# A change to a kernel

A Trainium2 kernel in raw Bass for eight cores. Each change is traced through the code before it is run; then its result is given, and at the end why.

## The inputs

From the reference program:

~~~python
kernel_name = 'mk_recurrent_d1_jaxref_2048_693f77'
~~~

The reference program's inputs, by name, type and shape, before any split over the cores:

~~~text
L0_attn_u: float32 [8, 2048, 2048]
L0_attn_W_in: float32 [10272, 2048]
L0_attn_W_out: float32 [2048, 4096]
L0_ffn_w1: float32 [8192, 2048]
L0_ffn_b1: float32 [8192]
L0_ffn_ln_g: float32 [8192]
L0_ffn_ln_b: float32 [8192]
L0_ffn_w2: float32 [2048, 8192]
L0_ffn_b2: float32 [2048]
~~~

## The kernel

This version passes the check below. Parts that the changes do not touch are left out, as marked.

~~~python
import numpy as np
from contextlib import ExitStack
import concourse.bass as bass
import concourse.mybir as mybir
from concourse.bass_utils import run_bass_kernel_spmd
F32 = mybir.dt.float32
BF16 = mybir.dt.bfloat16
F8 = mybir.dt.float8e4
AF = mybir.ActivationFunctionType
ALU = mybir.AluOpType
AX = mybir.AxisListType
MAGIC = 12582912.0
SC_ATT = 0.08838834764831845
NEG_HALF = -0.5
EPS = 1e-5
T, D, DI = 2048, 2048, 8192
NT, ND = 16, 16
# ... lines 18 to 20 left out
def build_nc():
    nc = bass.Bass("TRN2", target_bir_lowering=False)
    ctx = ExitStack()
    def inp(name, shape, dtype=F32):
        return nc.dram_tensor(name, shape, dtype, kind="ExternalInput").ap()
    def scr(name, shape, dtype):
        return nc.dram_tensor(name, shape, dtype, kind="Internal").ap()
    x_h = inp("x", [T, D])
    wv_h = inp("wv", [128, ND * 1024])
    wkq_h = inp("wkq", [10, 128, ND * 512])
    wout_h = inp("woutT", [4096, D])
    w1_h = inp("w1T", [D, DI])
    w2_h = inp("w2T", [DI, D])
    b1_h = inp("b1", [1, DI])
    g2_h = inp("lng", [1, DI])
    bb2_h = inp("lnb", [1, DI])
    b2_h = inp("b2", [1, D])
    cos_h = inp("cosT", [128, T])
    sin_h = inp("sinT", [128, T])
    tri_h = inp("trimask", [128, 1024])
    id_h = inp("ident", [128, 128])
    y_h = nc.dram_tensor("y", [T, D], F32, kind="ExternalOutput").ap()
    xq1_sc = scr("xq1_sc", [NT, 128, D], BF16)
    q_sc = scr("q_sc", [NKV, 128, NT, 4, 128], BF16)
    at_sc = scr("at_sc", [NT, 128, 4096], BF16)
    s_sc = scr("s_sc", [NT, 128, D], BF16)
    h_sc = scr("h_sc", [NT, 128, DI], F32)
    xq2_sc = scr("xq2_sc", [NT, 128, DI], BF16)
    w1t_sc = scr("w1t_sc", [8, 128, ND * 1024], F8)
# ... lines 50 to 57 stand in the diff
            sems[name] = ctx.enter_context(nc.semaphore(name))
        return sems[name]
    def sb(stack, name, shape, dtype, **kw):
        return stack.enter_context(nc.sbuf_tensor(name, shape, dtype, **kw))
    def pst(stack, name, shape, dtype):
        return stack.enter_context(nc.psum_tensor(name, shape, dtype))
    cpool = sb(ctx, "cpool", [128, 4], F32)
    nc.const_aps.register(F32, SC_ATT, cpool[:, 0:1])
    nc.const_aps.register(F32, NEG_HALF, cpool[:, 1:2])
# ... lines 67 to 72 stand in the diff
    c1c = sb(ctx, "c1c", [128, NT], F32)
    c2i = sb(ctx, "c2i", [128, 32], F32)
# ... lines 75 to 85 stand in the diff
    wv = sb(pa, "wv_sb", [128, ND * 1024], BF16)
    xld = [sb(pa, f"xld{j}", [128, D], F32) for j in range(3)]
# ... lines 88 to 94 stand in the diff
    pTq = [pst(pa, f"pTq{j}", [128, 1024], BF16) for j in range(2)]
    pV = [pst(pa, f"pV{j}", [128, 512], F32) for j in range(4)]
    pa.close()
    k_fm = sb(kv_ctx, "k_fm", [128, NKV * T], BF16, side="right")
    p2 = ExitStack()
# ... lines 100 to 106 stand in the diff
    pPr = [pst(p2, f"pPr{j}", [128, 1024], F32) for j in range(4)]
    p2.close()
    xn_ctx.close()
    p3 = ExitStack()
    qbuf = [sb(p3, f"qbuf{j}", [128, 4096], BF16) for j in range(2)]
    Pp = [sb(p3, f"Pp{j}", [128, 1024], BF16) for j in range(2)]
# ... lines 113 to 120 stand in the diff
    p3.close()
    kv_ctx.close()
    po = ExitStack()
    wob = [sb(po, f"wob{j}", [128, 32 * 512], BF16, side="right")
           for j in range(1)]
    pf = ExitStack()
    xq1b = sb(pf, "xq1b", [128, ND * T], BF16)
    w1b = [sb(pf, f"w1b{j}", [128, ND * 1024], F8) for j in range(2)]
    b1b = [sb(pf, f"b1b{j}", [128, 1024], F32) for j in range(2)]
# ... lines 130 to 137 stand in the diff
    pf.close()
    wob.append(sb(po, "wob1", [128, 32 * 512], BF16, side="right"))
    at = [sb(po, f"at{j}", [128, 4096], BF16) for j in range(3)]
    sst = [sb(po, f"sst{j}", [128, 512], BF16) for j in range(2)]
    gjunk = sb(po, "gjunk", [128, 2048], F8)
    gb2 = [sb(po, f"gb2{j}", [128, 4096], F32) for j in range(2)]
# ... lines 144 to 153 left out
    w2r = sb(pm, "w2r", [128, NOC * D], F8)
    x2q = [sb(pm, f"x2q{j}", [128, NOC * 128], BF16) for j in range(2)]
    b2bc = sb(pm, "b2bc", [128, D], F32)
    mz = [sb(pm, f"mz{j}", [128, D], F32) for j in range(2)]
    xcb = sb(pm, "xcb", [128, D], F32)
    scb = sb(pm, "scb", [128, D], BF16)
# ... lines 160 to 162 left out
        e.drain().then_inc(S("bar"), 1)
        e.wait_ge(S("bar"), 5 * k)
    def A_sync(s):
        def xload(i):
            if i >= 3:
                s.wait_ge(S("a_q"), i - 2)
# ... lines 169 to 195 stand in the diff
        def cols(i):
            b0 = 12 * (i % 2)
            return lambda k: stc[:, b0 + k:b0 + k + 1]
        def stats(i):
            c, bu = cols(i), xld[i % 3]
            v.wait_ge(S(f"a_x{i % 3}"), 16 * (i // 3 + 1))
# ... lines 202 to 208 left out
            v.tensor_scalar_add(c(VEPS), c(VAR), EPS).then_inc(S("a_var"), 1)
        def turned_q(i):
            xq_v = xqst[:].rearrange("p (dc t) -> p dc t", dc=ND)
# ... lines 212 to 221 left out
        for i in range(NT):
            c, bu = cols(i), xld[i % 3]
            v.wait_ge(S("a_inv"), i + 1)
            v.tensor_scalar(bu[:], bu[:], c(MU), c(INV), ALU.subtract,
                            ALU.mult)
# ... lines 227 to 230 left out
            v.tensor_scalar_add(c(M2E), c(M2E), EPS).then_inc(S("a_xn"), 1)
            v.reduce_max(c(MX), bu[:], AX.X, apply_absolute_value=True)
            v.wait_ge(S("a_rst"), i + 1)
            v.drain()
            m1 = m1c[:, i:i + 1]
            v.tensor_mul(m1, c(RST), c(MX))
            v.drain()
            v.tensor_scalar_max(m1, m1, EPS)
# ... lines 239 to 249 left out
            v.tensor_scalar(xqbf[:], bu[:], MAGIC, MAGIC, ALU.add,
                            ALU.subtract).then_inc(S("a_q"), 1)
        turned_q(NT - 1)
        barrier(v, 1)
    def A_act(s):
# ... lines 255 to 257 left out
        xn_v = xn_fm[:].rearrange("p (dc t) -> p dc t", dc=ND)
        def turned_x(i):
            for g in range(2):
                s.wait_ge(S("a_tn"), 2 * i + g + 1)
                s.copy(xn_v[:, g * 8:(g + 1) * 8, i * 128:(i + 1) * 128],
                       pTx[g][:].rearrange("p (j t) -> p j t", j=8)
                       ).then_inc(S("a_en"), 1)
        v_v = v_km[:].rearrange("p (kvh t) -> p kvh t", kvh=NKV)
        def v_out(i):
            for k in range(2):
                s.wait_ge(S("a_vmm"), 2 * i + k + 1)
                s.copy(v_v[:, 4 * k:4 * k + 4, i * 128:(i + 1) * 128],
# ... lines 270 to 281 stand in the diff
            s.activation(c(LNV), c(VEPS), AF.Ln)
            s.drain()
            s.activation(c(INV), c(LNV), AF.Exp,
                         scale=NEG_HALF).then_inc(S("a_inv"), 1)
            s.wait_ge(S("a_xn"), i + 1)
            s.activation(c(LNM), c(M2E), AF.Ln)
            s.drain()
            s.activation(c(RST), c(LNM), AF.Exp,
                         scale=NEG_HALF).then_inc(S("a_rst"), 1)
            if i >= 2:
                s.wait_ge(S("a_tn"), 2 * (i - 1))
            s.copy(xnbf[i % 2][:], bu[:]).then_inc(S("a_bf"), 1)
            s.wait_ge(S("a_qs"), i + 1)
# ... lines 295 to 304 stand in the diff
        for i in range(NT - 4, NT):
            v_out(i)
        barrier(s, 1)
    def A_pe(t):
        def turn_q(i):
            t.wait_ge(S("a_q"), i + 1)
            for g in range(2):
                if i >= 1:
                    t.wait_ge(S("a_eq"), 2 * (i - 1) + g + 1)
                for j in range(8):
                    dc = g * 8 + j
                    ins = t.transpose(pTq[g][:, j * 128:(j + 1) * 128],
                                      xqbf[:, dc * 128:(dc + 1) * 128],
                                      identb[:])
# ... lines 319 to 325 stand in the diff
                if u >= 4:
                    t.wait_ge(S("a_vev"), u - 3)
                for dc in range(ND):
                    ins = t.matmul(pV[u % 4][:],
                                   xn_fm[:, dc * T + i * 128:
                                         dc * T + (i + 1) * 128],
                                   wv[:, dc * 1024 + k * 512:
                                      dc * 1024 + (k + 1) * 512],
                                   start=(dc == 0), stop=(dc == ND - 1))
# ... lines 335 to 346 left out
                ins.then_inc(S("a_tn"), 1)
            if i >= 1:
                turn_q(i - 1)
            if i >= 3:
                proj_v(i - 3)
        turn_q(NT - 1)
# ... lines 353 to 359 stand in the diff
        g.wait_ge(S("a_st"), 16 * NT)
        barrier(g, 1)
# ... lines 362 to 389 stand in the diff
                for nb in range(2):
                    ins = t.matmul(
                        pPr[u % 4][:, nb * 512:(nb + 1) * 512],
                        wpr[b % 2][:, dc * 512 + h * 128:
                                   dc * 512 + (h + 1) * 128],
                        xn_fm[:, dc * T + tb * 1024 + nb * 512:
                              dc * T + tb * 1024 + (nb + 1) * 512],
                        start=(dc == 0), stop=(dc == ND - 1))
            ins.then_inc(S("p_mm"), 1)
        barrier(t, 2)
    def P_vec(v):
        v.wait_ge(S("rope_ld"), 32)
        for u in range(80):
            b, h, tb = u // 8, (u % 8) // 2, u % 2
            ps = pPr[u % 4]
            sl = slice(tb * 1024, (tb + 1) * 1024)
            if b < 2:
                kvh = b * 4 + h
                dst = k_fm[:, kvh * T + tb * 1024:kvh * T + (tb + 1) * 1024]
            else:
                dst = qstg[u % 2][:]
            v.wait_ge(S("p_mm"), u + 1)
            if u >= 18:
                v.wait_ge(S(f"p_st{u % 2}"), 16 * ((u - 16) // 2))
            v.drain()
            v.tensor_mul(a32[:], ps[:], cosT[:, sl])
            v.tensor_mul(b32[0:64, :], ps[64:128, :], ssT[0:64, sl])
            v.tensor_mul(b32[64:128, :], ps[0:64, :], ssT[64:128, sl])
            v.drain()
# ... lines 419 to 426 stand in the diff
                                                     qt=8)
                        ).then_inc(S(f"p_st{u % 2}"), 16)
# ... lines 429 to 574 stand in the diff
            s.dma_start(out=qbuf[qt % 2][:].rearrange("p (kvh f) -> p kvh f",
                                                      kvh=NKV),
# ... lines 577 to 588 stand in the diff
            qb = qbuf[qt % 2]
            if kt == 0 and kvp == 0:
                t.wait_ge(S(f"f_q{qt % 2}"), 16 * (qt // 2 + 1))
            if g >= 2:
                t.wait_ge(S("f_exp"), g - 1)
            for j in range(2):
                kvh = 2 * kvp + j
                ins = t.matmul(pS[g % 2][:, j * 512:(j + 1) * 512],
                               k_fm[:, kvh * T + kt * 128:
                                    kvh * T + (kt + 1) * 128],
                               qb[:, kvh * 512:(kvh + 1) * 512],
                               start=True, stop=True)
            ins.then_inc(S("f_s"), 1)
        def attend(a, kt):
            qt, kvp = blocks[a]
# ... lines 604 to 609 stand in the diff
                t.matmul(pAV[:, j * 512:(j + 1) * 512],
                         v_km[:, (kvh * 16 + kt) * 128:
                              (kvh * 16 + kt + 1) * 128],
                         Pp[g % 2][:, j * 512:(j + 1) * 512],
                         start=(kt == 0), stop=(kt == qt))
            for j in range(2):
                ins = t.matmul(pZ[:, j * 512:(j + 1) * 512], ones_bf[:],
                               Pp[g % 2][:, j * 512:(j + 1) * 512],
                               start=(kt == 0), stop=(kt == qt))
            ins.then_inc(S("f_av"), 1)
        for a, (qt, kvp) in enumerate(blocks):
            for kt in range(qt + 1):
                scores(a, kt)
                if kt >= 1:
                    attend(a, kt - 1)
# ... lines 625 to 630 stand in the diff
            v.tensor_tensor(pS[g % 2][:], pS[g % 2][:], tri2[:],
                            ALU.add).then_inc(S("f_mask"), 1)
            v.wait_ge(S("f_zr"), a + 1)
            if a >= 2:
# ... lines 635 to 643 stand in the diff
                g = step0[a] + kt
                if kt == qt:
                    s.wait_ge(S("f_mask"), a + 1)
                else:
                    s.wait_ge(S("f_s"), g + 1)
                if g >= 2:
                    s.wait_ge(S("f_av"), g - 1)
                s.activation(Pp[g % 2][:], pS[g % 2][:], AF.Exp,
                             scale=SC_ATT).then_inc(S("f_exp"), 1)
            s.wait_ge(S("f_av"), step0[a] + qt + 1)
            s.activation(zl[:], pZ[:], AF.Ln)
            s.drain()
            if a >= 1:
# ... lines 657 to 737 stand in the diff
            v.wait_ge(S(f"w2_st{c % 2}"), 16 * (c // 2))
        v.tensor_single_scalar(tb[:], buf[:], wsc[:, 4:5], ALU.is_lt,
                               saturate=False)
        v.drain()
        v.scalar_tensor_tensor(tb[:], buf[:], wsc[:, 3:4], tb[:], ALU.is_gt,
# ... lines 743 to 749 stand in the diff
        def w1_block(bp):
            if bp >= 2:
                s.wait_ge(S("h_mm"), (bp - 1) * NT)
                s.wait_ge(S("h_ev"), (bp - 1) * NT)
            s.dma_start(out=w1b[bp % 2][:], in_=w1t_sc[bp]
                        ).then_inc(S(f"h_w{bp % 2}"), 16)
            s.dma_start(out=b1b[bp % 2][:],
                        in_=b1_h[0, bp * 1024:(bp + 1) * 1024]
                        .partition_broadcast(128)
                        ).then_inc(S(f"h_b{bp % 2}"), 16)
# ... lines 760 to 762 left out
                        .rearrange("p (qt f) -> p qt f", qt=4),
                        in_=xq1_sc[4 * q:4 * q + 4].rearrange(
                            "qt d f -> d qt f")
                        ).then_inc(S(f"h_x{q}"), 16)
        w1_block(1)
        n = 0
# ... lines 769 to 779 stand in the diff
    def H_pe(t):
        for u in range(NUH):
            bp, qt = u // NT, u % NT
            if qt == 0:
                t.wait_ge(S(f"h_w{bp % 2}"), 16 * (bp // 2 + 1))
            if bp == 0 and qt % 4 == 0:
# ... lines 786 to 791 stand in the diff
                                   xq1b[:, qt * D + dc * 128:
                                        qt * D + (dc + 1) * 128],
                                   w1b[bp % 2][:, dc * 1024 + nb * 512:
                                               dc * 1024 + (nb + 1) * 512],
                                   start=(dc == 0), stop=(dc == ND - 1))
            ins.then_inc(S("h_mm"), 1)
        barrier(t, 4)
    def H_vec(v):
        def stats(b):
            v.wait_ge(S("h_gl"), 4 * (b + 1))
            for i in range(4):
                u = 4 * b + i
                bp, qt = u // NT, u % NT
                for nb in range(2):
                    k = (qt * 16 + bp * 2 + nb) * 6
# ... lines 807 to 810 left out
        for u in range(NUH):
            bp, qt = u // NT, u % NT
            b, i = u // 4, u % 4
            if qt == 0:
                v.wait_ge(S(f"h_b{bp % 2}"), 16 * (bp // 2 + 1))
            if i == 0 and b >= 2:
                v.wait_ge(S(f"h_st{b % 2}"), 16 * (b // 2))
                v.drain()
            v.wait_ge(S("h_mm"), u + 1)
            v.scalar_tensor_tensor(abuf[b % 2][:, i * 1024:(i + 1) * 1024],
                                   pF[u % 4][:], c1c[:, qt:qt + 1],
                                   b1b[bp % 2][:],
# ... lines 823 to 831 stand in the diff
        v.drain()
        for qt in range(NT):
            v.bn_aggr(agg[:, 2 * qt:2 * qt + 2],
                      hst[:, qt * 96:(qt + 1) * 96])
        v.drain()
        ag_v = agg[:].rearrange("p (qt k) -> p k qt", k=2)
        v.tensor_copy(mv[:, 0:16], ag_v[:, 0, :])
        v.tensor_scalar_add(mv[:, 16:32], ag_v[:, 1, :],
                            EPS).then_inc(S("h_var"), 1)
        while c < 64:
# ... lines 842 to 844 left out
    def H_act(s):
        c = 0
        for b in range(NBAT):
            ab = abuf[b % 2]
            for i in range(4):
                s.wait_ge(S("h_ev"), 4 * b + i + 1)
                s.activation(ab[:, i * 1024:(i + 1) * 1024],
                             ab[:, i * 1024:(i + 1) * 1024], AF.Silu)
            s.drain()
            for i in range(4):
# ... lines 855 to 864 stand in the diff
        s.activation(mv[:, 16:32], mv[:, 16:32], AF.Exp,
                     scale=NEG_HALF).then_inc(S("h_inv"), 1)
        barrier(s, 4)
    def H_pool(g):
        g.dma_start(out=wob[0][:].rearrange("p (h o) -> p h o", h=32),
                    in_=wout_h[:, 0:512].rearrange("(h p) o -> p h o", p=128)
                    ).then_inc(S("o_w0"), 16)
        def h_store(b):
            bp, qg = b // 4, b % 4
            g.wait_ge(S("h_gl"), 4 * (b + 1))
            g.dma_start(out=h_sc[4 * qg:4 * qg + 4, :,
                                 bp * 1024:(bp + 1) * 1024].rearrange(
                                     "q p o -> p q o"),
                        in_=abuf[b % 2][:].rearrange("p (q o) -> p q o", q=4)
# ... lines 879 to 891 stand in the diff
            c += 1
        for j in range(2):
            g.wait_ge(S(f"h_st{j}"), 16 * (NBAT // 2))
            g.wait_ge(S(f"w2_st{j}"), 16 * 32)
        g.wait_ge(S("h_inv"), 1)
        g.dma_start(out=mv_sc[:, :], in_=mv[:]).then_inc(S("h_mv"), 16)
        g.wait_ge(S("h_mv"), 16)
        barrier(g, 4)
    NS = 32
# ... lines 901 to 907 left out
    def O_load(s, u):
        s.dma_start(out=at[u % 3][:], in_=at_sc[u % NT]
                    ).then_inc(S(f"o_a{u % 3}"), 16)
    def G_sync(s):
# ... lines 912 to 919 left out
        for j, row in enumerate((g2_h, bb2_h)):
# ... lines 921 to 924 left out
        for k in range(1, NS):
            G_load(s, k)
        barrier(s, 5)
    def G_pe(t):
# ... lines 929 to 954 left out
        for k in range(NS - 3, NS):
# ... lines 956 to 958 left out
    def G_vec(v):
# ... lines 960 to 962 left out
        def affine(k):
            a, qt, th = ga[k % 3], k // 2, k % 2
            v.wait_ge(S(f"g_h{k % 3}"), 16 * (k // 3 + 1))
            v.scalar_tensor_tensor(a[:], a[:],
                                   mv2[:, th * 32 + qt:th * 32 + qt + 1],
                                   gb2[0][:], ALU.subtract, ALU.mult)
            v.drain()
            v.scalar_tensor_tensor(a[:], a[:],
                                   mv2[:, th * 32 + 16 + qt:
                                       th * 32 + 17 + qt],
                                   gb2[1][:], ALU.mult, ALU.add
                                   ).then_inc(S("g_y"), 1)
        def peak(k):
            v.drain()
            v.reduce_max(sc(k, 1), ga[k % 3][:], AX.X,
                         apply_absolute_value=True)
        def fold(k):
# ... lines 980 to 982 left out
            v.tensor_tensor(sc(k, 0), sc(k, 0), gs2[:, k % 2:k % 2 + 1],
                            ALU.add)
# ... lines 985 to 987 left out
            v.tensor_tensor(gst[:, b0 + 4:b0 + 5], sc(k, 0), sc(k, 2),
                            ALU.add)
            v.tensor_tensor(sc(k, 5), sc(k, 1), sc(k, 3), ALU.max)
            v.drain()
            v.tensor_scalar(sc(k, 4), sc(k, 4), 1.0 / DI, EPS, ALU.mult,
                            ALU.add).then_inc(S("g_ex"), 1)
        def scales(k):
            v.wait_ge(S("g_rst"), k + 1)
            v.tensor_scalar(sc(k, 5), sc(k, 5), sc(k, 6), EPS, ALU.mult,
# ... lines 997 to 999 left out
            v.tensor_scalar(c2i[:, cc:cc + 1], sc(k, 5), wsc[:, 5:6],
                            1.0 / 127.0, ALU.mult, ALU.mult)
            v.reciprocal(sc(k, 5), sc(k, 5))
            v.drain()
            v.tensor_scalar(sc(k, 7), sc(k, 6), sc(k, 5), 127.0, ALU.mult,
                            ALU.mult).then_inc(S("g_qs"), 1)
        def level(k):
# ... lines 1007 to 1009 left out
            v.tensor_single_scalar(gxq[k % 2][:], ga[k % 3][:], MAGIC,
                                   ALU.subtract).then_inc(S("g_xq"), 1)
# ... lines 1012 to 1015 left out
        for k in range(NS):
# ... lines 1017 to 1024 left out
        fold(NS - 1)
        level(NS - 2)
        scales(NS - 1)
        level(NS - 1)
        barrier(v, 5)
    def G_act(s):
# ... lines 1031 to 1033 left out
        def o_out(u):
# ... lines 1035 to 1037 left out
            s.copy(sst[u % 2][:], pO[u % 4][:]).then_inc(S("o_ev"), 1)
            if u + 3 < 64:
                O_load(s, u + 3)
        def turned(k):
# ... lines 1042 to 1044 left out
            for g in range(4):
                s.wait_ge(S("g_tr"), 4 * k + g + 1)
                s.copy(x2_v[:, :, :, 8 * g:8 * g + 8],
                       pT[g][:].rearrange("p (j t h) -> p t h j", j=8, h=2)
                       ).then_inc(S("g_te"), 1)
        def square(k):
# ... lines 1051 to 1054 left out
            s.activation(gjunk[:], ga[k % 3][:, 0:2048], AF.Square, saturate=False,
                         accum_out=sc(k, 0))
            s.drain()
            s.activation(gjunk[:], ga[k % 3][:, 2048:4096], AF.Square, saturate=False,
                         accum_out=gs2[:, k % 2:k % 2 + 1]
# ... lines 1060 to 1072 left out
        for k in range(NS):
# ... lines 1074 to 1086 left out
        rsq(NS - 1)
        shift(NS - 1)
        while u < 64:
            o_out(u)
            u += 1
        for k in range(NS - 3, NS):
            turned(k)
        barrier(s, 5)
    def G_pool(g):
# ... lines 1096 to 1107 left out
        def q_store(k):
            g.wait_ge(S("g_te"), 4 * (k + 1))
            g.dma_start(out=xq2_sc[k // 2, :, (k % 2) * 4096:
                                   (k % 2 + 1) * 4096],
                        in_=x2st[k % 2][:]).then_inc(S(f"g_st{k % 2}"), 16)
# ... lines 1113 to 1129 stand in the diff
        g.wait_ge(S("g_c2"), 16)
        for j in range(2):
            g.wait_ge(S(f"g_st{j}"), 16 * 16)
        for j in range(2):
            g.wait_ge(S(f"o_st{j}"), 16 * 32)
# ... lines 1135 to 1149 left out
        for qt in range(2, NT):
            acts(qt)
    def M_pe(t):
        for qt in range(NT):
# ... lines 1154 to 1157 left out
            for oc in range(NOC):
                if qt == 0 and oc % 4 == 0:
                    t.wait_ge(S(f"m_w{oc // 4}"), 16)
                for db in range(4):
                    ins = t.matmul(pM[2 * (qt % 2) + db // 2][
                                       :, (db % 2) * 512:(db % 2 + 1) * 512],
                                   x2_v[:, oc],
                                   w2r[:, oc * D + db * 512:
                                       oc * D + (db + 1) * 512],
# ... lines 1167 to 1169 left out
    def M_vec(v):
        v.wait_ge(S("m_c2"), 32)
        v.wait_ge(S("m_b2"), 16)
        for qt in range(NT):
# ... lines 1174 to 1176 left out
            for k in range(2):
                v.wait_ge(S("m_mm"), 2 * qt + k + 1)
                v.scalar_tensor_tensor(z[:, k * 1024:(k + 1) * 1024],
# ... lines 1180 to 1182 left out
                                       ALU.mult, ALU.add
# ... lines 1184 to 1191 left out
        for qt in range(NT):
# ... lines 1193 to 1203 left out
        for qt in range(NT):
# ... lines 1205 to 1260 left out
    ctx.close()
    return nc
def _rope_tables():
# ... lines 1264 to 1269 left out
    cos = np.cos(emb).astype(np.float32).T.copy()
    sin = np.sin(emb).astype(np.float32).T.copy()
    ss = sin.copy()
    ss[0:64] = -sin[0:64]
    return np.ascontiguousarray(cos), np.ascontiguousarray(ss)
def kernel(L0_attn_u, L0_attn_W_in, L0_attn_W_out, L0_ffn_w1, L0_ffn_b1,
# ... lines 1276 to 1278 left out
    wv = np.ascontiguousarray(
        w_in[4096:5120].reshape(1024, ND, 128).transpose(2, 1, 0)
        .reshape(128, ND * 1024))
    wkq = np.ascontiguousarray(
        w_in[5120:10240].reshape(10, 512, ND, 128).transpose(0, 3, 2, 1)
        .reshape(10, 128, ND * 512))
# ... lines 1285 to 1288 left out
    b1 = np.asarray(L0_ffn_b1, dtype=np.float32).reshape(1, DI)
    lng = np.asarray(L0_ffn_ln_g, dtype=np.float32).reshape(1, DI)
    lnb = np.asarray(L0_ffn_ln_b, dtype=np.float32).reshape(1, DI)
    b2 = np.asarray(L0_ffn_b2, dtype=np.float32).reshape(1, D)
# ... lines 1293 to 1299 left out
    for i in range(nb):
        in_maps.append(dict(
            x=np.ascontiguousarray(np.asarray(L0_attn_u[i],
                                              dtype=np.float32)),
            wv=wv, wkq=wkq, woutT=woutT, w1T=w1T, w2T=w2T, b1=b1, lng=lng,
# ... lines 1305 to 1310 left out
~~~

## The check

Each version is built for the chip and then run in the instruction-level simulator with its race detector on. The run must end, and the outputs must be finite and agree with the reference within bounds. A version can fail by a data race, a semaphore race, a deadlock, NaN or inf, wrong values, a read of memory that it has not written, or a refusal by the build. The simulator fills memory that was never written with NaN and refuses most reads of bytes that still belong to an earlier tile.

## Change 1, to the kernel above

~~~diff
--- before.py
+++ after.py
@@ -50,8 +50,6 @@
     w2t_sc = scr("w2t_sc", [128, NOC, D], F8)
     mv_sc = scr("mv_sc", [128, 32], F32)
     c2_sc = scr("c2_sc", [128, 32], F32)
-    wfold_sc = scr("wfold_sc", [2, 32], F32)
-    wrep_sc = scr("wrep_sc", [2, 128, 3], F32)
     sems = {}
     def S(name):
         if name not in sems:
@@ -67,6 +65,7 @@
     nc.const_aps.register(F32, -1.0, cpool[:, 2:3])
     nc.const_aps.register(F32, MAGIC, cpool[:, 3:4])
     ones_bf = sb(ctx, "ones_bf", [128, 128], BF16)
+    ones_f = sb(ctx, "ones_f", [128, 128], F32)
     identb = sb(ctx, "identb", [128, 128], BF16)
     identf = sb(ctx, "identf", [128, 128], F32)
     m1c = sb(ctx, "m1c", [128, NT], F32)
@@ -75,11 +74,11 @@
     c2c = sb(ctx, "c2c", [128, NT], F32)
     mv = sb(ctx, "mv", [128, 32], F32)
     wsc = sb(ctx, "wsc", [128, 8], F32)
-    srow = sb(ctx, "srow_w", [1, 96], F32)
     wacc = sb(ctx, "wacc", [128, 8], F32)
+    w1part = sb(ctx, "w1part", [128, 64], F32)
+    w2part = sb(ctx, "w2part", [128, 64], F32)
     kv_ctx = ExitStack()
     v_km = sb(kv_ctx, "v_km", [128, NKV * T], BF16, side="right")
-    tri2 = sb(kv_ctx, "tri2", [128, 1024], F32, side="right")
     xn_ctx = ExitStack()
     xn_fm = sb(xn_ctx, "xn_fm", [128, ND * T], BF16)
     pa = ExitStack()
@@ -88,7 +87,7 @@
     xnbf = [sb(pa, f"xnbf{j}", [128, D], BF16) for j in range(2)]
     xqbf = sb(pa, "xqbf", [128, D], BF16)
     xqst = sb(pa, "xqst", [128, D], BF16)
-    wstg = [sb(pa, f"wstg{j}", [128, 1024], F32) for j in range(2)]
+    w1a = [sb(pa, f"w1a{j}", [128, 2048], F32) for j in range(2)]
     bnst = sb(pa, "bnst", [128, 24], F32)
     stc = sb(pa, "stc", [128, 2 * 12], F32)
     pTx = [pst(pa, f"pTx{j}", [128, 1024], BF16) for j in range(2)]
@@ -100,7 +99,7 @@
     wpr = [sb(p2, f"wpr{j}", [128, ND * 512], BF16) for j in range(2)]
     cosT = sb(p2, "cosT_sb", [128, T], F32)
     ssT = sb(p2, "ssT_sb", [128, T], F32)
-    wst2 = [sb(p2, f"wst2{j}", [128, 1024], F32) for j in range(3)]
+    w1p = [sb(p2, f"w1p{j}", [128, 2048], F32) for j in range(2)]
     a32 = sb(p2, "a32", [128, 1024], F32)
     b32 = sb(p2, "b32", [128, 1024], F32)
     qstg = [sb(p2, f"qstg{j}", [128, 1024], BF16) for j in range(2)]
@@ -113,8 +112,9 @@
     zl = sb(p3, "zl", [128, 1024], F32)
     zr = sb(p3, "zr", [128, 1024], F32)
     atile = [sb(p3, f"atile{j}", [128, 1024], BF16) for j in range(2)]
-    wch1 = [sb(p3, f"wch1_{j}", [128, DI], F32) for j in range(2)]
-    tern1 = [sb(p3, f"tern1_{j}", [128, DI], F8) for j in range(2)]
+    tri2 = sb(p3, "tri2", [128, 1024], F32)
+    wch1 = [sb(p3, f"wch1_{j}", [128, 4096], F32) for j in range(2)]
+    tern1 = [sb(p3, f"tern1_{j}", [128, 4096], F8) for j in range(2)]
     pS = [pst(p3, f"pS{j}", [128, 1024], F32) for j in range(2)]
     pAV = pst(p3, "pAV", [128, 1024], F32)
     pZ = pst(p3, "pZ", [128, 1024], F32)
@@ -130,8 +130,6 @@
     abuf = [sb(pf, f"abuf{j}", [128, 4096], F32) for j in range(2)]
     wch2 = [sb(pf, f"wch2_{j}", [128, D], F32) for j in range(2)]
     tern2 = [sb(pf, f"tern2_{j}", [128, D], F8) for j in range(2)]
-    wjunk = sb(pf, "wjunk", [128, D], BF16)
-    wpart = sb(pf, "wpart", [128, 64], F32)
     hst = sb(pf, "hst", [128, NT * 96], F32)
     agg = sb(pf, "agg", [128, 2 * NT], F32)
     pF = [pst(pf, f"pF{j}", [128, 1024], F32) for j in range(4)]
@@ -169,27 +167,20 @@
             s.dma_start(out=xld[i % 3][:],
                         in_=x_h[i * 128:(i + 1) * 128, :]
                         ).then_inc(S(f"a_x{i % 3}"), 16)
-        def wload(n):
-            if n >= 2:
-                s.wait_ge(S("a_cast"), n - 1)
-            s.dma_start(out=wstg[n % 2][:],
-                        in_=wv_h[:, n * 1024:(n + 1) * 1024]
-                        ).then_inc(S(f"a_w{n % 2}"), 16)
         xload(0)
         s.dma_start(out=identf[:], in_=id_h[:, :]).then_inc(S("ident_ld"), 16)
         xload(1)
-        wload(0)
-        wload(1)
         xload(2)
-        for n in range(2, ND):
-            wload(n)
-        s.dma_start(out=tri2[:], in_=tri_h[:, :]).then_inc(S("const_ld"), 16)
         for i in range(3, NT):
             xload(i)
-        s.wait_ge(S("const_ld"), 16)
+            for n in range(2 * (i - 3), 2 * (i - 2)):
+                if n >= 2:
+                    s.wait_ge(S("w1_sum"), n - 1)
+                w1_piece(s, w1a[n % 2], n)
         barrier(s, 1)
     def A_vec(v):
         v.memset(ones_bf[:], 1.0)
+        v.memset(ones_f[:], 1.0)
         v.memset(cpool[:, 0:1], SC_ATT)
         v.memset(cpool[:, 2:3], -1.0)
         v.memset(cpool[:, 1:2], NEG_HALF).then_inc(S("const_v"), 1)
@@ -270,12 +261,7 @@
                        pV[(2 * i + k) % 4][:].rearrange("p (j t) -> p j t",
                                                         j=4)
                        ).then_inc(S("a_vev"), 1)
-        def cast(n):
-            s.wait_ge(S(f"a_w{n % 2}"), 16 * (n // 2 + 1))
-            s.copy(wv[:, n * 1024:(n + 1) * 1024], wstg[n % 2][:]
-                   ).then_inc(S("a_cast"), 1)
         s.wait_ge(S("const_v"), 1)
-        n = 0
         for i in range(NT):
             c, bu = cols(i), xld[i % 3]
             s.wait_ge(S("a_var"), i + 1)
@@ -295,10 +281,9 @@
             s.mul(bu[:], bu[:], c(QS)).then_inc(S("a_tqs"), 1)
             if i >= 1:
                 turned_x(i - 1)
-            for k in range(6):
-                if n < ND:
-                    cast(n)
-                    n += 1
+            if i >= 3:
+                for n in range(2 * (i - 3), 2 * (i - 2)):
+                    w1_sum(s, w1a[n % 2], n)
             if i >= 4:
                 v_out(i - 4)
         turned_x(NT - 1)
@@ -319,7 +304,8 @@
                 ins.then_inc(S("a_tq"), 1)
         def proj_v(i):
             if i == 0:
-                t.wait_ge(S("a_cast"), ND)
+                for n in range(4):
+                    t.wait_ge(S(f"a_w{n}"), 16)
             t.wait_ge(S("a_en"), 2 * (i + 1))
             for k in range(2):
                 u = 2 * i + k
@@ -353,7 +339,21 @@
         for i in range(NT - 3, NT):
             proj_v(i)
         barrier(t, 1)
+    def w1_piece(s, buf, n):
+        c, k = n // 4, n % 4
+        src = (w1_h[c * 128:(c + 1) * 128, k * 2048:(k + 1) * 2048]
+               if n < 64 else w2_h[(n - 64) * 128:(n - 63) * 128, :])
+        s.dma_start(out=buf[:], in_=src).then_inc(S(f"w1_in{n % 2}"), 16)
+    def w1_sum(s, buf, n):
+        s.wait_ge(S(f"w1_in{n % 2}"), 16 * (n // 2 + 1))
+        s.activation(buf[:], buf[:], AF.Abs,
+                     accum_out=(w1part if n < 64 else w2part)[
+                         :, n % 64:n % 64 + 1]).then_inc(S("w1_sum"), 1)
     def A_pool(g):
+        for n in range(4):
+            g.dma_start(out=wv[:, n * 4096:(n + 1) * 4096],
+                        in_=wv_h[:, n * 4096:(n + 1) * 4096]
+                        ).then_inc(S(f"a_w{n}"), 16)
         for i in range(NT):
             g.wait_ge(S("a_eq"), 2 * (i + 1))
             g.dma_start(out=xq1_sc[i], in_=xqst[:]).then_inc(S("a_st"), 16)
@@ -362,28 +362,20 @@
     def P_sync(s):
         s.dma_start(out=cosT[:], in_=cos_h[:, :]).then_inc(S("rope_ld"), 16)
         s.dma_start(out=ssT[:], in_=sin_h[:, :]).then_inc(S("rope_ld"), 16)
-        for n in range(80):
-            b, k = n // 8, n % 8
-            if n >= 3:
-                s.wait_ge(S("p_cast"), n - 2)
-            s.dma_start(out=wst2[n % 3][:],
-                        in_=wkq_h[b, :, k * 1024:(k + 1) * 1024]
-                        ).then_inc(S(f"p_w{n % 3}"), 16)
+        for n in range(26, 128):
+            if n >= 28:
+                s.wait_ge(S("w1_sum"), n - 1)
+            w1_piece(s, w1p[n % 2], n)
         barrier(s, 2)
     def P_act(s):
-        for n in range(80):
-            b, k = n // 8, n % 8
-            s.wait_ge(S(f"p_w{n % 3}"), 16 * (n // 3 + 1))
-            if b >= 2:
-                s.wait_ge(S("p_mm"), 8 * (b - 1))
-            s.copy(wpr[b % 2][:, k * 1024:(k + 1) * 1024], wst2[n % 3][:]
-                   ).then_inc(S("p_cast"), 1)
+        for n in range(26, 128):
+            w1_sum(s, w1p[n % 2], n)
         barrier(s, 2)
     def P_pe(t):
         for u in range(80):
             b, h, tb = u // 8, (u % 8) // 2, u % 2
             if u % 8 == 0:
-                t.wait_ge(S("p_cast"), 8 * (b + 1))
+                t.wait_ge(S(f"p_w{b % 2}"), 16 * (b // 2 + 1))
             if u >= 4:
                 t.wait_ge(S("p_rope"), u - 3)
             for dc in range(ND):
@@ -419,8 +411,18 @@
             v.tensor_add(dst, a32[:], b32[:]).then_inc(S("p_rope"), 1)
         barrier(v, 2)
     def P_pool(g):
+        def wkq_block(b):
+            if b >= 2:
+                g.wait_ge(S("p_mm"), 8 * (b - 1))
+            g.dma_start(out=wpr[b % 2][:], in_=wkq_h[b]
+                        ).then_inc(S(f"p_w{b % 2}"), 16)
+        wkq_block(0)
+        wkq_block(1)
+        wkq_block(2)
         for u in range(16, 80):
             b, h, tb = u // 8, (u % 8) // 2, u % 2
+            if u % 8 == 0 and b + 1 < 10:
+                wkq_block(b + 1)
             g.wait_ge(S("p_rope"), u + 1)
             g.dma_start(out=q_sc[b - 2, :, tb * 8:(tb + 1) * 8, h, :],
                         in_=qstg[u % 2][:].rearrange("p (qt t) -> p qt t",
@@ -429,146 +431,30 @@
         for j in range(2):
             g.wait_ge(S(f"p_st{j}"), 16 * 32)
         barrier(g, 2)
-    WN = (16,)
-    WF = (DI,)
-    WELEM = (D * DI,)
-    W_H = (w1_h,)
-    WCH = (wch1,)
-    WTN = (tern1,)
-    def w_load(s, wi, n):
-        nch, F = WN[wi], WF[wi]
-        c = n % nch
-        if n >= 2:
-            s.wait_ge(S(f"w{wi}_used"), n - 1)
-        s.dma_start(out=WCH[wi][n % 2][:, 0:F],
-                    in_=W_H[wi][c * 128:(c + 1) * 128, :]
-                    ).then_inc(S(f"w{wi}_ld{n % 2}"), 16)
-    def w_stat(v, wi, c):
-        F = WF[wi]
-        if c == 0:
-            v.memset(wacc[:, wi:wi + 1], 0.0)
-        v.wait_ge(S(f"w{wi}_ld{c % 2}"), 16 * (c // 2 + 1))
+    def w_scale(v, wi, tot, elems):
+        v.tensor_scalar(wacc[:, 4:5], tot, 1.0 / elems, EPS, ALU.mult,
+                        ALU.max)
         v.drain()
-        v.tensor_reduce(wacc[:, 2 + wi:3 + wi], WCH[wi][c % 2][:, 0:F], AX.X,
-                        ALU.add, apply_absolute_value=True)
+        v.tensor_scalar_mul(wsc[:, 3 * wi:3 * wi + 1], wacc[:, 4:5], 0.5)
+        v.tensor_scalar_mul(wsc[:, 3 * wi + 1:3 * wi + 2], wacc[:, 4:5], -0.5)
+        v.tensor_scalar_mul(wsc[:, 3 * wi + 2:3 * wi + 3], wacc[:, 4:5], 1.0)
         v.drain()
-        v.tensor_add(wacc[:, wi:wi + 1], wacc[:, wi:wi + 1],
-                     wacc[:, 2 + wi:3 + wi]).then_inc(S(f"w{wi}_used"), 1)
-    def w_scales_vec(v, wi):
-        col, SB = 4 + 2 * wi, 48 * wi
-        r = srow[0:1, :]
-        v.drain()
-        v.tensor_copy(wacc[:, col:col + 1],
-                      wacc[:, wi:wi + 1]).then_inc(S(f"w{wi}_fold"), 1)
-        for k, h in enumerate((64, 32)):
-            v.wait_ge(S(f"w{wi}_half"), 16 * (k + 1))
-            v.drain()
-            v.tensor_tensor(wacc[0:h, col:col + 1], wacc[0:h, col:col + 1],
-                            wacc[0:h, col + 1:col + 2],
-                            ALU.add).then_inc(S(f"w{wi}_fold"), 1)
-        v.wait_ge(S(f"w{wi}_row"), 32)
-        v.drain()
-        v.reduce_sum(r[:, SB + 32:SB + 33], r[:, SB:SB + 32], AX.X)
-        v.drain()
-        v.tensor_scalar_mul(r[:, SB + 33:SB + 34], r[:, SB + 32:SB + 33],
-                            1.0 / WELEM[wi])
-        v.drain()
-        v.tensor_scalar_max(r[:, SB + 36:SB + 37], r[:, SB + 33:SB + 34], EPS)
-        v.drain()
-        v.tensor_scalar_mul(r[:, SB + 34:SB + 35], r[:, SB + 36:SB + 37], 0.5)
-        v.tensor_scalar_mul(r[:, SB + 35:SB + 36], r[:, SB + 36:SB + 37],
-                            -0.5)
-        v.drain().then_inc(S(f"w{wi}_fold"), 1)
-        v.wait_ge(S(f"w{wi}_rep"), 16 * 9)
-        if wi == 0:
-            v.tensor_scalar(c1c[:], m1c[:], wsc[:, 2:3], 1.0 / 127.0,
-                            ALU.mult, ALU.mult)
-    def w_scales_pool(g, wi):
-        col, SB = 4 + 2 * wi, 48 * wi
-        for k, h in enumerate((64, 32)):
-            g.wait_ge(S(f"w{wi}_fold"), k + 1)
-            g.dma_start(out=wacc[0:h, col + 1:col + 2],
-                        in_=wacc[h:2 * h, col:col + 1]
-                        ).then_inc(S(f"w{wi}_half"), 16)
-        g.wait_ge(S(f"w{wi}_fold"), 3)
-        g.dma_start(out=wfold_sc[wi, :], in_=wacc[0:32, col:col + 1]
-                    ).then_inc(S(f"w{wi}_row"), 16)
-        g.wait_ge(S(f"w{wi}_row"), 16)
-        g.dma_start(out=srow[0:1, SB:SB + 32], in_=wfold_sc[wi, :]
-                    ).then_inc(S(f"w{wi}_row"), 16)
-        g.wait_ge(S(f"w{wi}_fold"), 4)
-        g.dma_start(out=wrep_sc[wi, 0:1, :], in_=srow[0:1, SB + 34:SB + 37]
-                    ).then_inc(S(f"w{wi}_rep"), 16)
-        for k in range(7):
-            n = 1 << k
-            g.wait_ge(S(f"w{wi}_rep"), 16 * (k + 1))
-            g.dma_start(out=wrep_sc[wi, n:2 * n, :], in_=wrep_sc[wi, 0:n, :]
-                        ).then_inc(S(f"w{wi}_rep"), 16)
-        g.wait_ge(S(f"w{wi}_rep"), 16 * 8)
-        g.dma_start(out=wsc[:, 3 * wi:3 * wi + 3], in_=wrep_sc[wi, :, :]
-                    ).then_inc(S(f"w{wi}_rep"), 16)
-    def w_tern(v, wi, c):
-        nch, F = WN[wi], WF[wi]
-        n = nch + c
-        buf, tb = WCH[wi][n % 2], WTN[wi][c % 2]
-        v.wait_ge(S(f"w{wi}_ld{n % 2}"), 16 * (n // 2 + 1))
-        if c >= 2:
-            v.wait_ge(S(f"w{wi}_st{c % 2}"), 16 * (c // 2))
-        v.drain()
-        v.tensor_single_scalar(tb[:, 0:F], buf[:, 0:F],
-                               wsc[:, 3 * wi + 1:3 * wi + 2], ALU.is_lt,
-                               saturate=False)
-        v.drain()
-        v.scalar_tensor_tensor(tb[:, 0:F], buf[:, 0:F],
-                               wsc[:, 3 * wi:3 * wi + 1], tb[:, 0:F],
-                               ALU.is_gt, ALU.subtract,
-                               saturate=False).then_inc(S(f"w{wi}_used"), 1)
-    def w_store(g, wi, c):
-        nch, F = WN[wi], WF[wi]
-        tb = WTN[wi][c % 2]
-        g.wait_ge(S(f"w{wi}_used"), nch + c + 1)
-        g.dma_start(out=w1t_sc[:, :, c * 1024:(c + 1) * 1024].rearrange(
-                        "ob d o -> d ob o"),
-                    in_=tb[:, 0:F].rearrange("d (ob o) -> d ob o", ob=8)
-                    ).then_inc(S(f"w{wi}_st{c % 2}"), 16)
-    def w_steps(wi):
-        return 2 * WN[wi] + 1
-    def w_sync(s, wi, k):
-        nch = WN[wi]
-        if k == 0:
-            w_load(s, wi, 0)
-            w_load(s, wi, 1)
-        elif k < nch - 1:
-            w_load(s, wi, k + 1)
-        elif k == nch:
-            w_load(s, wi, nch)
-            w_load(s, wi, nch + 1)
-        elif nch < k < 2 * nch - 1:
-            w_load(s, wi, k + 1)
-    def w_vec(v, wi, k):
-        nch = WN[wi]
-        if k < nch:
-            w_stat(v, wi, k)
-        elif k == nch:
-            w_scales_vec(v, wi)
-        else:
-            w_tern(v, wi, k - nch - 1)
-    def w_pool(g, wi, k):
-        nch = WN[wi]
-        if k == nch:
-            w_scales_pool(g, wi)
-        elif k > nch:
-            w_store(g, wi, k - nch - 1)
-    def w_pool_end(g, wi):
-        for j in range(2):
-            g.wait_ge(S(f"w{wi}_st{j}"), 16 * (WN[wi] // 2))
     blocks = [(qt, kvp) for qt in range(NT) for kvp in range(4)]
     step0 = {}
     n_steps = 0
     for a, (qt, kvp) in enumerate(blocks):
         step0[a] = n_steps
         n_steps += qt + 1
+    def w1_load(s, n):
+        c, hf = n // 2, n % 2
+        if n >= 2:
+            s.wait_ge(S("w1_tern"), n - 1)
+        s.dma_start(out=wch1[n % 2][:],
+                    in_=w1_h[c * 128:(c + 1) * 128,
+                             hf * 4096:(hf + 1) * 4096]
+                    ).then_inc(S(f"w1_ld{n % 2}"), 16)
     def F_sync(s):
+        s.dma_start(out=tri2[:], in_=tri_h[:, :]).then_inc(S("const_ld"), 16)
         for qt in range(NT):
             if qt >= 2:
                 s.wait_ge(S("f_s"), step0[4 * (qt - 2) + 3] + qt - 2 + 1)
@@ -577,12 +463,13 @@
                         in_=q_sc[:, :, qt, :, :].rearrange(
                             "kvh hd g t -> hd kvh (g t)")
                         ).then_inc(S(f"f_q{qt % 2}"), 16)
-            for kvp in range(4):
-                k = qt * 4 + kvp
-                if k < w_steps(0):
-                    w_sync(s, 0, k)
+            for n in range(2 * qt, 2 * qt + 2):
+                w1_load(s, n)
         barrier(s, 3)
     def F_pe(t):
+        t.wait_ge(S("w1_red"), 1)
+        t.matmul(pAV[:, 0:1], ones_f[:], wacc[:, 0:1], start=True, stop=True
+                 ).then_inc(S("w1_tot"), 1)
         def scores(a, kt):
             qt, kvp = blocks[a]
             g = step0[a] + kt
@@ -604,6 +491,8 @@
             g = step0[a] + kt
             if kt == 0 and a >= 1:
                 t.wait_ge(S("f_at"), a)
+            if kt == 0 and a == 0:
+                t.wait_ge(S("w1_sc"), 1)
             t.wait_ge(S("f_exp"), g + 1)
             for j in range(2):
                 kvh = 2 * kvp + j
@@ -625,6 +514,12 @@
             attend(a, qt)
         barrier(t, 3)
     def F_vec(v):
+        v.reduce_sum(wacc[:, 0:1], w1part[:], AX.X).then_inc(S("w1_red"), 1)
+        v.wait_ge(S("w1_tot"), 1)
+        w_scale(v, 0, pAV[:, 0:1], D * DI)
+        v.tensor_scalar(c1c[:], m1c[:], wsc[:, 2:3], 1.0 / 127.0,
+                        ALU.mult, ALU.mult).then_inc(S("w1_sc"), 1)
+        v.wait_ge(S("const_ld"), 16)
         for a, (qt, kvp) in enumerate(blocks):
             g = step0[a] + qt
             v.wait_ge(S("f_s"), g + 1)
@@ -635,9 +530,13 @@
                 v.wait_ge(S(f"f_st{a % 2}"), 16 * (a // 2))
             v.tensor_tensor(atile[a % 2][:], pAV[:], zr[:],
                             ALU.mult).then_inc(S("f_at"), 1)
-            if a < w_steps(0):
-                w_vec(v, 0, a)
+            if 16 <= a < 48:
+                w1_stt(v, a - 16)
         barrier(v, 3)
+    def at_store(s, a):
+        qt, kvp = blocks[a]
+        s.dma_start(out=at_sc[qt, :, kvp * 1024:(kvp + 1) * 1024],
+                    in_=atile[a % 2][:]).then_inc(S(f"f_st{a % 2}"), 16)
     def F_act(s):
         for a, (qt, kvp) in enumerate(blocks):
             for kt in range(qt + 1):
@@ -657,81 +556,54 @@
                 s.wait_ge(S("f_at"), a)
             s.activation(zr[:], zl[:], AF.Exp,
                          scale=-1.0).then_inc(S("f_zr"), 1)
+            if a >= 1:
+                at_store(s, a - 1)
+        s.wait_ge(S("f_at"), 64)
+        at_store(s, 63)
+        for j in range(2):
+            s.wait_ge(S(f"f_st{j}"), 16 * 32)
         barrier(s, 3)
+    def w1_stt(v, n):
+        tb = tern1[n % 2]
+        v.wait_ge(S("w1_lt"), n + 1)
+        v.scalar_tensor_tensor(tb[:], wch1[n % 2][:], wsc[:, 0:1], tb[:],
+                               ALU.is_gt, ALU.subtract,
+                               saturate=False).then_inc(S("w1_tern"), 1)
     def F_pool(g):
-        for a, (qt, kvp) in enumerate(blocks):
-            g.wait_ge(S("f_at"), a + 1)
-            g.dma_start(out=at_sc[qt, :, kvp * 1024:(kvp + 1) * 1024],
-                        in_=atile[a % 2][:]).then_inc(S(f"f_st{a % 2}"), 16)
-            if a < w_steps(0):
-                w_pool(g, 0, a)
+        def store(n):
+            c, hf = n // 2, n % 2
+            g.wait_ge(S("w1_tern"), n + 1)
+            g.dma_start(out=w1t_sc[4 * hf:4 * hf + 4, :,
+                                   c * 1024:(c + 1) * 1024].rearrange(
+                                       "ob d o -> d ob o"),
+                        in_=tern1[n % 2][:].rearrange("d (ob o) -> d ob o",
+                                                      ob=4)
+                        ).then_inc(S(f"w1_st{n % 2}"), 16)
+        g.wait_ge(S("w1_sc"), 1)
+        for n in range(32):
+            g.wait_ge(S(f"w1_ld{n % 2}"), 16 * (n // 2 + 1))
+            if n >= 2:
+                g.wait_ge(S(f"w1_st{n % 2}"), 16 * (n // 2))
+            g.tensor_single_scalar(tern1[n % 2][:], wch1[n % 2][:],
+                                   wsc[:, 1:2], ALU.is_lt,
+                                   saturate=False).then_inc(S("w1_lt"), 1)
+            if n >= 1:
+                store(n - 1)
+        store(31)
         for j in range(2):
-            g.wait_ge(S(f"f_st{j}"), 16 * 32)
-        w_pool_end(g, 0)
+            g.wait_ge(S(f"w1_st{j}"), 16 * 16)
         barrier(g, 3)
     NBP = 8
     NUH = NBP * NT
     NBAT = NUH // 4
-    TERN_U = 58
+    TERN_U = 4
     def w2_load(s, n):
-        c = n % 64
         if n >= 2:
             s.wait_ge(S("w2_used"), n - 1)
-        s.dma_start(out=wch2[n % 2][:], in_=w2_h[c * 128:(c + 1) * 128, :]
+        s.dma_start(out=wch2[n % 2][:], in_=w2_h[n * 128:(n + 1) * 128, :]
                     ).then_inc(S(f"w2_ld{n % 2}"), 16)
-    def w2_sum(s, c):
-        s.wait_ge(S(f"w2_ld{c % 2}"), 16 * (c // 2 + 1))
-        s.drain()
-        s.activation(wjunk[:], wch2[c % 2][:], AF.Abs,
-                     accum_out=wpart[:, c:c + 1]).then_inc(S("w2_used"), 1)
-    def w2_scale_step(v, k):
-        r = srow[0:1, :]
-        if k == 0:
-            v.wait_ge(S("w2_used"), 64)
-            v.reduce_sum(wacc[:, 6:7], wpart[:], AX.X).then_inc(S("w2_fold"), 1)
-        elif k <= 2:
-            h = 64 if k == 1 else 32
-            v.wait_ge(S("w2_half"), 16 * k)
-            v.drain()
-            v.tensor_tensor(wacc[0:h, 6:7], wacc[0:h, 6:7], wacc[0:h, 7:8],
-                            ALU.add).then_inc(S("w2_fold"), 1)
-        elif k == 3:
-            v.wait_ge(S("w2_row"), 32)
-            v.drain()
-            v.reduce_sum(r[:, 80:81], r[:, 48:80], AX.X)
-            v.drain()
-            v.tensor_scalar(r[:, 84:85], r[:, 80:81], 1.0 / (DI * D), EPS,
-                            ALU.mult, ALU.max)
-            v.drain()
-            v.tensor_scalar_mul(r[:, 82:83], r[:, 84:85], 0.5)
-            v.tensor_scalar_mul(r[:, 83:84], r[:, 84:85], -0.5)
-            v.drain().then_inc(S("w2_fold"), 1)
-        else:
-            v.wait_ge(S("w2_rep"), 16 * 9)
-    def w2_scale_pool(g):
-        for k, h in enumerate((64, 32)):
-            g.wait_ge(S("w2_fold"), k + 1)
-            g.dma_start(out=wacc[0:h, 7:8], in_=wacc[h:2 * h, 6:7]
-                        ).then_inc(S("w2_half"), 16)
-        g.wait_ge(S("w2_fold"), 3)
-        g.dma_start(out=wfold_sc[1, :], in_=wacc[0:32, 6:7]
-                    ).then_inc(S("w2_row"), 16)
-        g.wait_ge(S("w2_row"), 16)
-        g.dma_start(out=srow[0:1, 48:80], in_=wfold_sc[1, :]
-                    ).then_inc(S("w2_row"), 16)
-        g.wait_ge(S("w2_fold"), 4)
-        g.dma_start(out=wrep_sc[1, 0:1, :], in_=srow[0:1, 82:85]
-                    ).then_inc(S("w2_rep"), 16)
-        for k in range(7):
-            n = 1 << k
-            g.wait_ge(S("w2_rep"), 16 * (k + 1))
-            g.dma_start(out=wrep_sc[1, n:2 * n, :], in_=wrep_sc[1, 0:n, :]
-                        ).then_inc(S("w2_rep"), 16)
-        g.wait_ge(S("w2_rep"), 16 * 8)
-        g.dma_start(out=wsc[:, 3:6], in_=wrep_sc[1, :, :]
-                    ).then_inc(S("w2_rep"), 16)
     def w2_tern(v, c):
-        n = 64 + c
+        n = c
         buf, tb = wch2[n % 2], tern2[c % 2]
         v.wait_ge(S(f"w2_ld{n % 2}"), 16 * (n // 2 + 1))
         if c >= 2:
@@ -743,7 +615,7 @@
                                ALU.subtract,
                                saturate=False).then_inc(S("w2_used"), 1)
     def w2_store(g, c):
-        g.wait_ge(S("w2_used"), 64 + c + 1)
+        g.wait_ge(S("w2_used"), c + 1)
         g.dma_start(out=w2t_sc[:, c, :], in_=tern2[c % 2][:]
                     ).then_inc(S(f"w2_st{c % 2}"), 16)
     def H_sync(s):
@@ -769,11 +641,10 @@
         for bp in range(NBP):
             if bp >= 2:
                 w1_block(bp)
-            for k in range(16):
-                if n < 128:
-                    w2_load(s, n)
-                    n += 1
-        while n < 128:
+            for k in range(8 if bp >= 2 else 4):
+                w2_load(s, n)
+                n += 1
+        while n < 64:
             w2_load(s, n)
             n += 1
         barrier(s, 4)
@@ -786,6 +657,11 @@
                 t.wait_ge(S(f"h_x{qt // 4}"), 16)
             if u >= 4:
                 t.wait_ge(S("h_ev"), u - 3)
+            if u == TERN_U:
+                t.wait_ge(S("w2_red"), 1)
+                t.matmul(pF[u % 4][:, 0:1], ones_f[:], wacc[:, 6:7],
+                         start=True, stop=True).then_inc(S("w2_tot"), 1)
+                t.wait_ge(S("w2_sc"), 1)
             for dc in range(ND):
                 for nb in range(2):
                     ins = t.matmul(pF[u % 4][:, nb * 512:(nb + 1) * 512],
@@ -823,9 +699,14 @@
                                    ALU.mult, ALU.add).then_inc(S("h_ev"), 1)
             if i == 3 and b >= 1:
                 stats(b - 1)
-            if TERN_U - 5 <= u < TERN_U:
-                w2_scale_step(v, u - TERN_U + 5)
-            if u >= TERN_U and c < 64:
+            if u == TERN_U - 2:
+                v.reduce_sum(wacc[:, 6:7], w2part[:], AX.X
+                             ).then_inc(S("w2_red"), 1)
+            if u == TERN_U - 1:
+                v.wait_ge(S("w2_tot"), 1)
+                w_scale(v, 1, pF[TERN_U % 4][:, 0:1], D * DI)
+                v.drain().then_inc(S("w2_sc"), 1)
+            if u >= TERN_U and u % 2 == 0 and c < 64:
                 w2_tern(v, c)
                 c += 1
         stats(NBAT - 1)
@@ -855,10 +736,6 @@
                 s.activation(ab[:, i * 1024:(i + 1) * 1024],
                              ab[:, i * 1024:(i + 1) * 1024],
                              AF.Gelu).then_inc(S("h_gl"), 1)
-            for k in range(5):
-                if c < 64:
-                    w2_sum(s, c)
-                    c += 1
         s.wait_ge(S("h_var"), 1)
         s.activation(mv[:, 16:32], mv[:, 16:32], AF.Ln)
         s.drain()
@@ -879,13 +756,11 @@
                         ).then_inc(S(f"h_st{b % 2}"), 16)
         c = 0
         for u in range(NUH):
-            if u >= TERN_U and c < 64:
+            if u >= TERN_U and u % 2 == 0 and c < 64:
                 w2_store(g, c)
                 c += 1
             if u % 4 == 1 and u >= 5:
                 h_store(u // 4 - 1)
-            if u == TERN_U - 5:
-                w2_scale_pool(g)
         h_store(NBAT - 1)
         while c < 64:
             w2_store(g, c)
@@ -1113,17 +988,17 @@
         wout_block(1)
         u = 0
         for k in range(NS):
+            if k >= 3:
+                q_store(k - 3)
             while u < 64 and u < 2 * k + 1:
                 s_store(u)
                 u += 1
                 if u == 18 or u == 34:
                     wout_block(2 + (u - 18) // 16)
-            if k >= 4:
-                q_store(k - 4)
         while u < 64:
             s_store(u)
             u += 1
-        for k in range(NS - 4, NS):
+        for k in range(NS - 3, NS):
             q_store(k)
         g.wait_ge(S("g_qs"), NS)
         g.dma_start(out=c2_sc[:, :], in_=c2i[:]).then_inc(S("g_c2"), 16)
~~~

### Trace

1. Hunks in order, what each alters.
 - DRAM scratch `wfold_sc` and `wrep_sc` go. `srow`, `wjunk` and `wpart` go. `ones_f` [128,128] F32, `w1part` and `w2part` [128,64] F32 come.
 - `tri2` moves from `kv_ctx` (right) to `p3` (left). `wstg` becomes `w1a` (2 x 8192 B), `wst2` (3 x 4096 B) becomes `w1p` (2 x 8192 B). `wch1` and `tern1` are halved to 4096 columns.
 - A: `wload`/`cast` go; Pool loads `wv` with casting DMAs on `a_w0..3`; Sync loads W1 pieces (`w1_in0/1`) and ACT sums them (`w1_sum`).
 - P: Pool casts `wkq_h[b]` into `wpr` (`p_w0/1`); Sync and ACT go on with pieces 26 to 127.
 - F: total by a ones matmul into `pAV[:, 0:1]` (`w1_red`, `w1_tot`, `w1_sc`); ternarising is split between Pool (`w1_lt`) and Vector (`w1_tern`); attention stores move to the ACT queue.
 - H: `TERN_U` 58 to 4, 64 loads of `wch2` instead of 128, scale by a matmul into `pF[0][:, 0:1]` (`w2_red`, `w2_tot`, `w2_sc`).
 - G: `q_store(k - 3)` now comes before the `s_store` loop.

2. Space in P. `xn_fm` 65536, `v_km` 32768, `k_fm` 32768, `wpr` 32768, `cosT` and `ssT` 16384, `w1p` 16384, `a32` and `b32` 8192, `qstg` 4096: 208896 B. The `ctx` tensors: 16+256+512+256+512+64+64+128+64+128+32+32+256+256 = 2576 B. The sum is 211472 B against about 208 KiB, so about 1.3 KB remain. A holds about 191 KB, F less. It fits.

3. Phase A: can the piece loads stall the x loads? At i=3 Sync issues `xload(3)` after `a_q >= 1`, then pieces 0 and 1 with no wait. At i=4, pieces 2 and 3 wait for `w1_sum >= 1` and `>= 2`, which ACT reaches at the end of its own iteration 3. That iteration needs tile 3, already issued, and `xload(4)`, needed by a possible look-ahead, stands before piece 2. At i=15 pieces 24 and 25 need 23 and 24; ACT has 24 after i=14. Each piece is waited for by ACT before barrier 1. No cycle on the printed lines.

4. Phase P. Sync starts at n=26, with n=28 waiting for `w1_sum >= 27`, the completed sum of piece 26, which frees `w1p[0]`. The counts of `w1_in` run on: piece 26 needs 16*14, after 13 even pieces in A. Pool: `wkq_block(2)` waits for `p_mm >= 8`, block 0 done, before it overwrites `wpr[0]`. At u=16 block 3 waits for 16. At u=24 block 4 waits for `p_mm >= 24`; units up to 23 need stores only up to 21, already issued. u=64 loads block 9, the last. The cast from F32 to BF16 is on the Pool queue, as the Trainium skill's DMA page requires. It runs through.

5. F, the total. `w1part` columns 0 to 63 were all written by ACT before barrier 2. Vector reduces them and increments `w1_red`; PE waits for 1 and writes `pAV[:, 0:1]`; Vector waits for `w1_tot`. Might `attend(0, 0)` overwrite `pAV` while Vector still reads it? `if kt == 0 and a == 0: t.wait_ge(S("w1_sc"), 1)` holds it, and `w1_sc` rides on the `c1c` write behind two drains. `scores` meanwhile writes `pS`, other banks. `tri2` is covered by `v.wait_ge(S("const_ld"), 16)`.

6. F, the loads. In `F_sync` the body of `for qt in range(NT)` is: the `f_s` wait, the `qbuf[qt % 2]` DMA, then `for n in range(2 * qt, 2 * qt + 2): w1_load(s, n)`. And `w1_load` has `if n >= 2: s.wait_ge(S("w1_tern"), n - 1)`.
 - qt=0: `qbuf[0]` loaded, n=0 and n=1 issued with no wait.
 - qt=1: `qbuf[1]` loaded, then n=2 waits for `w1_tern >= 1`.
 Who raises `w1_tern`? Only `w1_stt`, called by Vector under `if 16 <= a < 48: w1_stt(v, a - 16)`. The first call is at a=16, that is `blocks[16] = (4, 0)`.

7. Can Vector reach a=16 while Sync stands at n=2? For a=8, qt=2, PE meets `t.wait_ge(S(f"f_q{qt % 2}"), 16 * (qt // 2 + 1))`, which is `f_q0 >= 32`. Only the `qbuf` DMA of qt=0 has incremented `f_q0`, so it holds 16. The DMA for qt=2 is the next turn of the Sync loop, behind the wait for `w1_tern >= 1` on the same stream.
 - PE stops at `scores(8, 0)`; the scores of a=0 to 7 need only qt=0 and qt=1.
 - Vector finishes a=7 and stops at a=8 on `f_s >= g + 1`, far short of a=16.
 - ACT stops at a=8 on `f_mask` or `f_s`.
 - Pool has written both lt tiles (`w1_lt` = 2), and at n=1 `store(0)` waits for `w1_tern >= 1`.
 Could another engine load `qbuf` or raise `w1_tern`? The printed F functions have no other writer of either. The cycle is Sync -> Vector at a=16 -> PE at a=8 -> Sync, and no timing can break it.

8. Is the loop perhaps outside `for qt`? It uses `qt` at the indentation of the `qbuf` DMA, so it is inside. Even there, qt=2 and 3 would need `w1_tern` up to 6 before `qbuf` for qt=4.

9. Other places. The Pool `tensor_single_scalar` has SBUF operands only, F32 in and F8 out; the Trainium skill does not say that Pool refuses `is_lt` or that output. `at_store` on ACT waits for `f_at >= a` before the store of a-1. H: PE writes `pF[0][:, 0:1]` at u=4 after `h_ev >= 1`; `w2_red` comes at Vector u=2 and `w2_sc` at u=3, which need `h_mm` only up to 4, so no cycle. `tern2` stores follow the same parity rule on Vector and Pool. G: `q_store` waits for `g_te` only, and the deciding G lines are left out.

10. Weighing. A, P and the scale computation hold on the printed lines. Phase F should stop on every schedule once the scores of qt=1 are done: Sync waits for a `w1_tern` that can come only in query tile 4, while it still owes the load of query tile 2. A build refusal of the Pool compare would come earlier but has no support. The forecast is a deadlock.

Verdict before the run: it deadlocks (chance of passing: 3 in 100).

### Result

The version deadlocked.

~~~text
DeadlockException: Deadlock detected!
simulate(): machine quiescent with 5 timeline(s) still parked — deadlock:
  Core 0: SP waits for DVE, DVE waits for PE, PE waits for SP.
  Core 0: SP is stuck at I-339 (EventSemaphore, just before kernel.py:452): w1_tern (Sem115) is 0 and must be >= 1. DVE I-21983 (TensorScalarPtr, kernel.py:569) would add 1, but comes 46 instructions after I-21937, where DVE is stuck; 31 more instructions would add to it.
  Core 0: DVE is stuck at I-21937 (EventSemaphore, just before kernel.py:526): f_s (Sem116) is 12 and must be >= 15. PE I-4631 (Matmult, kernel.py:483) would add 1, but comes 3 instructions after I-4628, where PE is stuck; 531 more instructions would add to it.
  Core 0: PE is stuck at I-4628 (EventSemaphore, just before kernel.py:483): f_q0 (Sem111) is 16 and must be >= 32. SP I-344 (DMACopy, kernel.py:461) would add 16, but comes 5 instructions after I-339, where SP is stuck; 6 more instructions would add to it.
  Core 0: ACT is stuck at I-24917 (EventSemaphore, just before kernel.py:550): f_s (Sem116) is 12 and must be >= 13. PE I-4631 (Matmult, kernel.py:483) would add 1, but comes 3 instructions after I-4628, where PE is stuck; 531 more instructions would add to it.
  Core 0: PL is stuck at I-28427 (EventSemaphore, just before kernel.py:576): w1_tern (Sem115) is 0 and must be >= 1. DVE I-21983 (TensorScalarPtr, kernel.py:569) would add 1, but comes 46 instructions after I-21937, where DVE is stuck; 31 more instructions would add to it.
~~~

## Trying a fix

Step 7 found it: SP owes the second f_q0 increment while w1_tern is 0, and f_s is 12 against 15. The fault is `16 <= a < 48`. Ternarising must follow the loads, two per query tile: chunk n at block 2n, since block n would outrun them.

~~~diff
--- before.py
+++ after.py
@@ -531,6 +531,6 @@
             v.tensor_tensor(atile[a % 2][:], pAV[:], zr[:],
                             ALU.mult).then_inc(S("f_at"), 1)
-            if 16 <= a < 48:
-                w1_stt(v, a - 16)
+            if a % 2 == 0:
+                w1_stt(v, a // 2)
         barrier(v, 3)
     def at_store(s, a):
~~~

Load n, from n=2 on, needs scores only through block 2n-4, where chunk n-2 raises `w1_tern`, before block 2n. The query load of tile qt needs chunk 2qt-3, finished at block 4qt-6, before block 4qt. Chunk 31 falls at block 62, so all 32 counts arrive and no buffer changes. Phase H recounts without a cycle. The reordered `q_store` in phase G rests partly on left-out lines, and phases after F have not yet run; that is the main remaining risk. Chance of passing: 88 in 100.

The patched version passed the check.

The run confirms that SP, PE and Vector leave the cycle, that phases H and G finish, and that the outputs stay within the bounds; the patched version was not run on a chip. No wait is added. Every part of the change stays, but the ternarising window 16 to 47 becomes the even blocks 0 to 62, so Vector's `w1_lt` waits now begin in the early query tiles. The loads could be moved instead: with the window left at 16 to 47, `F_sync` could issue four chunks per query tile from tile 4 on. That was not run.

## Why change 1 failed

The deciding rule is in the code: each engine's stream runs in order, so a wait can be met only by increments reachable from what its stream issued before it.

Before the change the loads kept step with Vector. The load at step k needed at most `w0_used >= k`, which Vector raised by a=k-1 for k up to 16 and by a=k after that, in a tile whose `qbuf` DMA SP had already issued.

A chip would hang too; the Trainium skill's hang page names unsatisfiable semaphore waits as a cause.

The trace in hindsight. Steps 6 and 7 decided it, and both hold. Step 7 left ACT open between `f_mask` and `f_s`; the message shows that it was `f_s`.

The first run reached the simulator, so the build accepted the space of step 2 (which takes the left-out `NKV` as 8) and the Pool `is_lt` of step 9. The patched version keeps that compare with its F8 output and passes, so its values hold in the simulator. It also runs through phases H and G, whose order step 9 judged, G partly on left-out lines.

To carry over. When loads are put on a stream that also feeds another engine, or the increment of their buffer-free semaphore is moved to a later point, check that the increment can be reached using only what that stream issued before the wait.
